# A change to a kernel

A Trainium2 kernel in raw Bass. Each change is traced through the code before it is run; then its result is given, and at the end why.

## The kernel

This version passes the check below.

~~~python
from contextlib import ExitStack
import concourse.bass as bass
import numpy as np
from concourse import mybir
F32 = mybir.dt.float32
BF16 = mybir.dt.bfloat16
F16 = mybir.dt.float16
I32 = mybir.dt.int32
ALU = mybir.AluOpType
ACT = mybir.ActivationFunctionType
AX = mybir.AxisListType
P = 128
B, F, E, U = 2048, 39, 64, 128
D, H1, H2 = 16, 512, 256
TB = 128
NB = 2 * TB
STEPS = B // NB
ROWS = 1000
CH = 8
KP = ROWS // CH
N_ONEHOT = 12
PAIRS = N_ONEHOT // 2
PARTS = 3
J = 3
EG = 22
PITCH = J * EG
KT = J * F
UNITS = EG // 2
ORDER = [(g // 2, g % 2, j) for g in range(EG) for j in range(J) if g + EG * j < E]
QUADS = len(ORDER) // 4
FIRST_OF_UNIT = [min(n for n, o in enumerate(ORDER) if o[0] == u) for u in range(UNITS)] + [E]
SQ = 3
OHR = 3
JOBS = [
    (1, "look", (0, 0)), (1, "look", (0, 1)), (2, "mlp", 0),
    (3, "look", (1, 0)), (3, "look", (1, 1)), (4, "mlp", 1),
    (5, "look", (2, 0)), (5, "look", (2, 1)), (6, "mlp", 2),
    (7, "look", (3, 0)), (7, "look", (3, 1)), (8, "mlp", 3),
    (9, "look", (4, 0)), (9, "look", (4, 1)),
    (10, "look", (5, 0)), (10, "look", (5, 1)),
]
LOOKS = 2 * PAIRS
MLP_READS = [2, 4, 6, 7]
MLPS = MLP_READS[-1]
def build(nc, tables, ids, ids_by_field, dense_t, w_t, w1, b1, w2, b2, w3, out):
    with ExitStack() as ctx:
        def sb(name, shape, dt):
            return ctx.enter_context(nc.sbuf_tensor(name, shape, dt))
        def pb(name, shape, dt):
            return ctx.enter_context(nc.psum_tensor(name, shape, dt))
        def sem(name):
            return ctx.enter_context(nc.semaphore(name))
        x = [sb(f"x{k}", [P, F * PITCH], F32) for k in range(4)]
        x_slots = [t[:, :].rearrange("p (f c) -> p f c", c=PITCH) for t in x]
        idx = [sb(f"idx{k}", [P, F], I32) for k in range(4)]
        idb = sb("idb", [KP, N_ONEHOT, NB], I32)
        idh = [sb(f"idh{k}", [KP, N_ONEHOT, NB], F16) for k in range(2)]
        onehot = [sb(f"onehot{k}", [KP, CH, 2, NB], BF16) for k in range(OHR)]
        shared = sb("shared", [P, max(N_ONEHOT * CH * E, UNITS * 2 * NB)], F32)
        stage = shared[0:KP, 0:N_ONEHOT * CH * E].rearrange("p (f c e) -> p f c e", f=N_ONEHOT, c=CH)
        xt = shared[0:KT, 0:UNITS * 2 * NB].rearrange("p (u g b) -> p u g b", u=UNITS, g=2)
        table = sb("table", [KP, N_ONEHOT, CH, PARTS, E], BF16)
        row_no = sb("row_no", [KP, CH], F32)
        wj = [sb(f"wj{j}", [KT, U], F32) for j in range(J)]
        ident = sb("ident", [P, P], F32)
        ones = sb("ones", [P, P], F32)
        sq = [sb(f"sq{k}", [P, 4 * NB], F32) for k in range(SQ)]
        acc = [sb(f"acc{k}", [P, 4 * NB], F32) for k in range(2)]
        z = [sb(f"z{k}", [P, NB], F32) for k in range(2)]
        dense = sb("dense", [P, B], F32)
        w1z = sb("w1z", [P, H1], F32)
        w1d = sb("w1d", [P, H1], F32)
        w2s = sb("w2s", [P, H1 // P, H2], F32)
        w3s = sb("w3s", [P, H2 // P], F32)
        b1s = sb("b1s", [P, H1 // P], F32)
        b2s = sb("b2s", [P, H2 // P], F32)
        h1 = sb("h1", [P, H1 // P, NB], F32)
        h2 = sb("h2", [P, H2 // P, NB], F32)
        y = [sb(f"y{k}", [1, NB], F32) for k in range(2)]
        delta = [pb(f"delta{k}", [P, 4 * NB], F32) for k in range(2)]
        turned = [pb(f"turned{k}", [P, 2, 2, TB], F32) for k in range(2)]
        side = [pb(f"side{k}", [P, 512], F32) for k in range(2)]
        idx_in = [sem(f"idx_in{k}") for k in range(4)]
        gathered = [sem(f"gathered{k}") for k in range(4)]
        idb_in = sem("idb_in")
        tables_in = [sem(f"tables_in{k}") for k in range(PAIRS)]
        wj_in = sem("wj_in")
        mlp_in = sem("mlp_in")
        stored = [sem(f"stored{k}") for k in range(2)]
        pads_zero = sem("pads_zero")
        ones_set = sem("ones_set")
        wj_zero = sem("wj_zero")
        dense_zero = sem("dense_zero")
        ident_set = sem("ident_set")
        rows_set = sem("rows_set")
        part1 = sem("part1")
        rest1 = sem("rest1")
        part2 = sem("part2")
        split = sem("split")
        cast = sem("cast")
        hot = sem("hot")
        looked = sem("looked")
        filled = sem("filled")
        turned_up = sem("turned_up")
        xt_ready = sem("xt_ready")
        projected = sem("projected")
        squared = sem("squared")
        summed = sem("summed")
        z_ready = sem("z_ready")
        mlp_done = sem("mlp_done")
        mlp_read = sem("mlp_read")
        out_row = out.rearrange("b o -> o b")
        GATHERS = F - N_ONEHOT
        at_units = lambda s: s * UNITS
        at_quads = lambda s: s * QUADS
        at_sums = lambda s: s * (QUADS - 1)
        at_looks = lambda s: (s + 1) * LOOKS
        at_pairs = lambda s: (s + 1) * PAIRS
        at_mlps = lambda s: (s - 1) * 4
        at_reads = lambda s: (s - 1) * MLPS
        def wait(eng, semaphore, value):
            if not isinstance(value, int) or value > 0:
                eng.wait_ge(semaphore, value)
        def supersteps(eng, step, first, last):
            assert (last - first) % 2 == 1
            with eng.Fori(0, (last - first + 1) // 2) as i:
                for k in range(2):
                    step(i * 2 + (first + k), (first + k) % 2)
        with nc.Block() as block:
            @block.sync
            def _(sp):
                def load_idx(s, k):
                    sp.dma_start(idx[k][:, :], ids[bass.ds((s * 2 + k % 2) * TB, TB), :]).then_inc(idx_in[k], 16)
                def load_idb(s):
                    src = ids_by_field[:, bass.ds(s * NB, NB)]
                    sp.dma_start(idb[:, :, :], src.partition_broadcast(KP)).then_inc(idb_in, 16)
                load_idx(0, 0)
                load_idx(0, 1)
                load_idb(0)
                for k in range(PAIRS):
                    for q in (2 * k, 2 * k + 1):
                        sp.dma_start(stage[:, q, :, :], tables[q].rearrange("(p c) e -> p c e", c=CH)).then_inc(tables_in[k], 16)
                load_idx(1, 2)
                load_idx(1, 3)
                sp.wait_ge(cast, 2)
                load_idb(1)
                sp.wait_ge(wj_zero, J)
                for j in range(J):
                    sp.dma_start(wj[j][j:KT:J, :], w_t).then_inc(wj_in, 16)
                sp.dma_start(w1z[:, :], w1[0:P, :]).then_inc(mlp_in, 16)
                sp.wait_ge(dense_zero, 2)
                sp.dma_start(w1d[0:D, :], w1[P:P + D, :]).then_inc(mlp_in, 16)
                sp.dma_start(dense[0:D, :], dense_t).then_inc(mlp_in, 16)
                sp.dma_start(w2s[:, :, :], w2.rearrange("(k p) n -> p k n", p=P)).then_inc(mlp_in, 16)
                with nc.allow_non_contiguous_dma(reason="small vectors, once"):
                    sp.dma_start(w3s[:, :], w3.rearrange("(k p) o -> p (k o)", p=P)).then_inc(mlp_in, 16)
                    sp.dma_start(b1s[:, :], b1.rearrange("(k p) -> p k", p=P)).then_inc(mlp_in, 16)
                    sp.dma_start(b2s[:, :], b2.rearrange("(k p) -> p k", p=P)).then_inc(mlp_in, 16)
                def step(s, p):
                    for k in (2 * p, 2 * p + 1):
                        sp.wait_ge(gathered[k], (s - p) * (8 * GATHERS))
                        load_idx(s, k)
                    sp.wait_ge(cast, s * 2)
                    load_idb(s)
                supersteps(sp, step, 2, STEPS - 1)
                for k in range(2):
                    sp.wait_ge(stored[k], 16 * (STEPS // 2))
            @block.gpsimd
            def _(pool):
                def gather(s, p, first=False):
                    if not first:
                        pool.wait_ge(turned_up, at_units(s - 1))
                    for k in (2 * p, 2 * p + 1):
                        pool.wait_ge(idx_in[k], 16 if first else s * 8 + (16 - 8 * p))
                        if not first:
                            pool.nop(nofuse=True)
                        for f in range(N_ONEHOT, F):
                            pool.indirect_dma_start(
                                x_slots[k][:, f, 0:E], None, tables[f],
                                bass.IndirectOffsetOnAxis(idx[k][:, f:f + 1], 0),
                            ).then_inc(gathered[k], 16)
                pool.iota(row_no[:, :], [[1, CH]], base=0, channel_multiplier=CH,
                          allow_small_or_imprecise_dtypes=True).then_inc(rows_set, 1)
                pool.wait_ge(ones_set, 1)
                pool.affine_select(ident[:, :], ones[:, :], [[-1, P]], ALU.is_equal, 0.0,
                                   base=0, channel_multiplier=1).then_inc(ident_set, 1)
                gather(0, 0, first=True)
                gather(1, 1, first=True)
                supersteps(pool, gather, 2, STEPS - 1)
            @block.tensor
            def _(pe):
                def free_bank(s, n):
                    known = isinstance(s, int)
                    for back in range(3):
                        for m in reversed(range(n if back == 0 else len(JOBS))):
                            kind, what = JOBS[m][1:]
                            there = not known or (s - back >= 1 if kind == "mlp" else -1 <= s - back < STEPS - 1)
                            if m % 2 == n % 2 and there:
                                if kind == "look":
                                    pe.wait_ge(filled, at_looks(s - back) + 2 * what[0] + what[1] + 1)
                                else:
                                    pe.wait_ge(mlp_read, at_reads(s - back) + MLP_READS[what])
                                return
                def look_up(s, n, k, h):
                    free_bank(s, n)
                    if h == 0:
                        pe.wait_ge(hot, at_pairs(s) + k + 1)
                    if isinstance(s, int) and s == -1 and h == 0:
                        pe.wait_ge(split, k + 1)
                    for q in range(2):
                        for c in range(CH):
                            mm = pe.matmul(side[n % 2][:, q * PARTS * E:(q + 1) * PARTS * E],
                                           onehot[k % OHR][:, c, q, h * TB:(h + 1) * TB],
                                           table[:, 2 * k + q, c, :, :].rearrange("p r e -> p (r e)"),
                                           start=c == 0, stop=c == CH - 1)
                    mm.then_inc(looked, 1)
                def mlp(s, n, part, p):
                    if part == 0:
                        pe.wait_ge(z_ready, s)
                    else:
                        pe.wait_ge(mlp_read, at_reads(s) + MLP_READS[part - 1])
                    free_bank(s, n)
                    bank = side[n % 2]
                    if part < 2:
                        for m in range(2):
                            cols = slice((2 * part + m) * P, (2 * part + m + 1) * P)
                            o = bank[:, m * NB:(m + 1) * NB]
                            pe.matmul(o, w1z[:, cols], z[1 - p][:, :], start=True, stop=False)
                            mm = pe.matmul(o, w1d[:, cols], dense[:, bass.ds((s - 1) * NB, NB)],
                                           start=False, stop=True)
                    elif part == 2:
                        for m in range(2):
                            for k in range(H1 // P):
                                mm = pe.matmul(bank[:, m * NB:(m + 1) * NB], w2s[:, k, m * P:(m + 1) * P],
                                               h1[:, k, :], start=k == 0, stop=k == H1 // P - 1)
                    else:
                        for k in range(H2 // P):
                            mm = pe.matmul(bank[0:1, 0:NB], w3s[:, k:k + 1], h2[:, k, :],
                                           start=k == 0, stop=k == H2 // P - 1)
                    mm.then_inc(mlp_done, 1)
                def transpose(s, u, p):
                    if u == 0:
                        for k in (2 * p, 2 * p + 1):
                            pe.wait_ge(gathered[k], (s - p) * (8 * GATHERS) + 16 * GATHERS)
                        pe.wait_ge(filled, at_looks(s))
                    wait(pe, xt_ready, at_units(s) + (u - 1 if u >= 2 else 0))
                    for g in range(2):
                        for h in range(2):
                            e0 = 2 * u + g
                            mm = pe.transpose(turned[u % 2][0:KT, g, h, :], x[2 * p + h][:, e0:e0 + EG * (KT - 1) + 1:EG],
                                              ident[:, :])
                    mm.then_inc(turned_up, 1)
                def project(s, u):
                    pe.wait_ge(xt_ready, at_units(s) + u + 1)
                    for n in range(FIRST_OF_UNIT[u], FIRST_OF_UNIT[u + 1]):
                        _, g, j = ORDER[n]
                        quad = n // 4
                        if n % 4 == 0:
                            wait(pe, squared, at_quads(s) + quad - 1)
                        mm = pe.matmul(delta[quad % 2][:, (n % 4) * NB:(n % 4 + 1) * NB], wj[j][:, :],
                                       xt[:, u, g, :], start=True, stop=True)
                        if n % 4 == 3:
                            mm.then_inc(projected, 1)
                def step(s, p, look=True, run_mlp=True):
                    transpose(s, 0, p)
                    for u in range(UNITS):
                        if u + 1 < UNITS:
                            transpose(s, u + 1, p)
                        project(s, u)
                        for n, (at, kind, what) in enumerate(JOBS):
                            if at == u and kind == "look" and look:
                                look_up(s, n, *what)
                            if at == u and kind == "mlp" and run_mlp:
                                mlp(s, n, what, p)
                pe.wait_ge(pads_zero, 4)
                pe.wait_ge(ident_set, 1)
                for n, (_, kind, what) in enumerate(JOBS):
                    if kind == "look":
                        look_up(-1, n, *what)
                pe.wait_ge(wj_in, 16 * J)
                step(0, 0, run_mlp=False)
                pe.wait_ge(mlp_in, 16 * 7)
                supersteps(pe, step, 1, STEPS - 2)
                step(STEPS - 1, 1, look=False)
                for n, (_, kind, what) in enumerate(JOBS):
                    if kind == "mlp":
                        mlp(STEPS, n, what, 0)
            @block.scalar
            def _(act):
                def cast_ids(s, p, half):
                    cols = slice(0, 4) if half == 0 else slice(4, N_ONEHOT)
                    if half == 0:
                        act.wait_ge(idb_in, s * 16 + 16)
                        wait(act, hot, at_pairs(s - 2))
                    act.activation(idh[p][:, cols, :], idb[:, cols, :], ACT.Copy).then_inc(cast, 1)
                def copy_turned(s, u):
                    act.wait_ge(turned_up, at_units(s) + u + 1)
                    wait(act, projected, at_quads(s - 1) + (FIRST_OF_UNIT[u + 1] - 1) // 4 + 1)
                    act.activation(xt[:, u, :, :], turned[u % 2][0:KT, :, :, :].rearrange("p g h b -> p g (h b)"),
                                   ACT.Copy).then_inc(xt_ready, 1)
                def square(s, quad, p):
                    act.wait_ge(projected, at_quads(s) + quad + 1)
                    if quad == 0:
                        wait(act, z_ready, s - 1)
                        to = acc[p]
                    else:
                        wait(act, summed, at_sums(s) + quad - 1 - (SQ - 1))
                        to = sq[(quad - 1) % SQ]
                    act.activation(to[:, :], delta[quad % 2][:, :], ACT.Square).then_inc(squared, 1)
                def read_mlp(s, n, part, p):
                    act.wait_ge(mlp_done, at_mlps(s) + part + 1)
                    bank = side[n % 2]
                    if part < 3:
                        to, bias = ((h1, b1s), (h1, b1s), (h2, b2s))[part]
                        for m in range(2):
                            k = 2 * part + m if part < 2 else m
                            act.activation(to[:, k, :], bank[:, m * NB:(m + 1) * NB], ACT.Relu,
                                           bias=bias[:, k:k + 1]).then_inc(mlp_read, 1)
                    else:
                        wait(act, stored[1 - p], 8 * (s - 2 + p))
                        act.activation(y[1 - p][:, :], bank[0:1, 0:NB], ACT.Copy).then_inc(mlp_read, 1)
                        act.wait_ge(mlp_read, at_reads(s) + MLPS)
                        act.dma_start(out_row[:, bass.ds((s - 1) * NB, NB)], y[1 - p][:, :]).then_inc(stored[1 - p], 16)
                def step(s, p, look=True, run_mlp=True):
                    copy_turned(s, 0)
                    if look:
                        cast_ids(s + 1, 1 - p, 0)
                    for u in range(UNITS):
                        if u + 1 < UNITS:
                            copy_turned(s, u + 1)
                        if u == 0 and look:
                            cast_ids(s + 1, 1 - p, 1)
                        for quad in range(QUADS):
                            if FIRST_OF_UNIT[u] <= 4 * quad + 3 < FIRST_OF_UNIT[u + 1]:
                                square(s, quad, p)
                        for n, (at, kind, what) in enumerate(JOBS):
                            if at == u and kind == "mlp" and run_mlp:
                                read_mlp(s, n, what, p)
                cast_ids(0, 0, 0)
                cast_ids(0, 0, 1)
                for k in range(PAIRS):
                    pair = slice(2 * k, 2 * k + 2)
                    act.wait_ge(tables_in[k], 32)
                    act.activation(table[:, pair, :, 0, :], stage[:, pair, :, :], ACT.Copy).then_inc(part1, 1)
                    if k:
                        pair = slice(2 * k - 2, 2 * k)
                        act.wait_ge(rest1, k)
                        act.activation(table[:, pair, :, 1, :], stage[:, pair, :, :], ACT.Copy).then_inc(part2, 1)
                act.wait_ge(rest1, PAIRS)
                act.activation(table[:, N_ONEHOT - 2:N_ONEHOT, :, 1, :], stage[:, N_ONEHOT - 2:N_ONEHOT, :, :],
                               ACT.Copy).then_inc(part2, 1)
                step(0, 0, run_mlp=False)
                act.wait_ge(mlp_in, 16 * 7)
                supersteps(act, step, 1, STEPS - 2)
                step(STEPS - 1, 1, look=False)
                for n, (_, kind, what) in enumerate(JOBS):
                    if kind == "mlp":
                        read_mlp(STEPS, n, what, 0)
            @block.vector
            def _(dve):
                def make_hot(s, k, p):
                    dve.wait_ge(cast, (s + 1) * 2 + (1 if 2 * k + 2 <= 4 else 2))
                    wait(dve, looked, at_looks(s) + 2 * (k - OHR) + 2)
                    for c in range(CH):
                        ins = dve.tensor_scalar(onehot[k % OHR][:, c, :, :], idh[p][:, 2 * k:2 * k + 2, :],
                                                row_no[:, c:c + 1], None, ALU.is_equal)
                    ins.then_inc(hot, 1)
                def fill(s, n, k, h, p):
                    dve.wait_ge(looked, at_looks(s) + 2 * k + h + 1)
                    parts = side[n % 2][:, 0:2 * PARTS * E].rearrange("p (q r e) -> p q e r", q=2, r=PARTS)
                    dve.tensor_reduce(x_slots[2 * p + h][:, 2 * k:2 * k + 2, 0:E], parts, AX.X, ALU.add).then_inc(filled, 1)
                def add(s, quad, p):
                    if quad == 0:
                        return
                    dve.wait_ge(squared, at_quads(s) + quad + 1)
                    if quad > 1:
                        dve.wait_ge(summed, at_sums(s) + quad - 1)
                    dve.tensor_tensor(acc[p][:, :], acc[p][:, :], sq[(quad - 1) % SQ][:, :], ALU.add).then_inc(summed, 1)
                    if quad == QUADS - 1:
                        dve.wait_ge(summed, at_sums(s) + quad)
                        dve.tensor_reduce(z[p][:, :], acc[p][:, :].rearrange("p (e b) -> p b e", e=4), AX.X,
                                          ALU.add).then_inc(z_ready, 1)
                def step(s, p, look=True):
                    if look:
                        make_hot(s, 0, 1 - p)
                        make_hot(s, 1, 1 - p)
                    for u in range(UNITS):
                        for quad in range(QUADS):
                            if FIRST_OF_UNIT[u] <= 4 * quad + 3 < FIRST_OF_UNIT[u + 1]:
                                add(s, quad, p)
                        for n, (at, kind, what) in enumerate(JOBS):
                            if at == u and kind == "look" and look:
                                k, h = what
                                fill(s, n, k, h, 1 - p)
                                if h == 1 and k + 2 < PAIRS:
                                    make_hot(s, k + 2, 1 - p)
                dve.memset(ones[:, :], 1.0).then_inc(ones_set, 1)
                for j in range(J):
                    dve.memset(wj[j][:, :], 0.0).then_inc(wj_zero, 1)
                for t in x_slots:
                    dve.memset(t[:, :, E:PITCH], 0.0).then_inc(pads_zero, 1)
                dve.memset(w1d[:, :], 0.0).then_inc(dense_zero, 1)
                dve.memset(dense[:, :], 0.0).then_inc(dense_zero, 1)
                dve.wait_ge(rows_set, 1)
                make_hot(-1, 0, 0)
                make_hot(-1, 1, 0)
                for k in range(PAIRS + 1):
                    if k < PAIRS:
                        pair = slice(2 * k, 2 * k + 2)
                        dve.wait_ge(part1, k + 1)
                        dve.tensor_tensor(stage[:, pair, :, :], stage[:, pair, :, :], table[:, pair, :, 0, :],
                                          ALU.subtract).then_inc(rest1, 1)
                    if k:
                        pair = slice(2 * k - 2, 2 * k)
                        dve.wait_ge(part2, k)
                        dve.tensor_tensor(table[:, pair, :, 2, :], stage[:, pair, :, :], table[:, pair, :, 1, :],
                                          ALU.subtract).then_inc(split, 1)
                for n, (_, kind, what) in enumerate(JOBS):
                    if kind == "look":
                        k, h = what
                        fill(-1, n, k, h, 0)
                        if h == 1 and k + 2 < PAIRS:
                            make_hot(-1, k + 2, 0)
                step(0, 0)
                supersteps(dve, step, 1, STEPS - 2)
                step(STEPS - 1, 1, look=False)
def kernel(**inputs):
    import concourse.bacc as bacc
    from concourse.bass_utils import run_bass_kernel_spmd as run
    nc = bacc.Bacc("TRN2", target_bir_lowering=False, num_devices=1)
    arrays = {}
    def put(name, a):
        a = np.ascontiguousarray(a)
        arrays[name] = a
        return nc.dram_tensor(name, a.shape, mybir.dt.from_np(a.dtype), kind="ExternalInput").ap()
    small = [f for f in range(F) if inputs[f"tbl_{f}"].shape[0] == ROWS][:N_ONEHOT]
    slots = small + [f for f in range(F) if f not in small]
    ids = np.asarray(inputs["ids"])
    tables = [put(f"tbl_{f}", inputs[f"tbl_{f}"]) for f in slots]
    args = [
        put("ids", ids[:, slots]),
        put("ids_by_field", ids[:, small].T),
        put("dense_t", np.asarray(inputs["dense_ctx"]).T),
        put("w_t", np.asarray(inputs["L0_rec_inner_w"])[:, slots].T),
    ]
    args += [put(n, inputs[n]) for n in ("W_top1", "b_top1", "W_top2", "b_top2", "W_top3")]
    out = nc.dram_tensor("out", (B, 1), F32, kind="ExternalOutput").ap()
    build(nc, tables, *args, out)
    r = run(nc, [arrays], core_ids=[0])
    return r.results[0]["out"]
~~~

## The check

Each version is built for the chip and then run in the instruction-level simulator with its race detector on. The run must end, and the outputs must be finite and agree with the reference within bounds. A version can fail by a data race, a semaphore race, a deadlock, NaN or inf, wrong values, a read of memory that it has not written, or a refusal by the build. The simulator fills memory that was never written with NaN and refuses most reads of bytes that still belong to an earlier tile.

## Change 1, to the kernel above

~~~diff
--- before.py
+++ after.py
@@ -5,6 +5,7 @@
 F32 = mybir.dt.float32
 BF16 = mybir.dt.bfloat16
 F16 = mybir.dt.float16
+F32R = mybir.dt.float32r
 I32 = mybir.dt.int32
 ALU = mybir.AluOpType
 ACT = mybir.ActivationFunctionType
@@ -15,11 +16,11 @@
 TB = 128
 NB = 2 * TB
 STEPS = B // NB
-ROWS = 1000
-CH = 8
-KP = ROWS // CH
-N_ONEHOT = 12
-PAIRS = N_ONEHOT // 2
+KP = 125
+PAIR_CH = [8] * 6 + [10]
+PAIRS = len(PAIR_CH)
+N_ONEHOT = 2 * PAIRS
+MAX_CH = max(PAIR_CH)
 PARTS = 3
 J = 3
 EG = 22
@@ -29,16 +30,19 @@
 ORDER = [(g // 2, g % 2, j) for g in range(EG) for j in range(J) if g + EG * j < E]
 QUADS = len(ORDER) // 4
 FIRST_OF_UNIT = [min(n for n, o in enumerate(ORDER) if o[0] == u) for u in range(UNITS)] + [E]
+XR = 4
 SQ = 3
+LAST_IN_RING = lambda n, ring, k: max(m for m in range(n) if m % ring == k)
 OHR = 3
-JOBS = [
-    (1, "look", (0, 0)), (1, "look", (0, 1)), (2, "mlp", 0),
-    (3, "look", (1, 0)), (3, "look", (1, 1)), (4, "mlp", 1),
-    (5, "look", (2, 0)), (5, "look", (2, 1)), (6, "mlp", 2),
-    (7, "look", (3, 0)), (7, "look", (3, 1)), (8, "mlp", 3),
-    (9, "look", (4, 0)), (9, "look", (4, 1)),
-    (10, "look", (5, 0)), (10, "look", (5, 1)),
-]
+STAGES = 4
+PLAN = [(1, 0), (2, 1), (2, "mlp"), (4, 2), (4, "mlp"), (5, 3), (6, "mlp"), (7, 4), (8, "mlp"), (8, 5), (10, 6)]
+JOBS = []
+for _at, _what in PLAN:
+    if _what == "mlp":
+        JOBS.append((_at, "mlp", sum(kind == "mlp" for _, kind, _ in JOBS)))
+    else:
+        JOBS += [(_at, "look", (_what, h)) for h in range(2)]
+assert len(JOBS) % 2 == 0
 LOOKS = 2 * PAIRS
 MLP_READS = [2, 4, 6, 7]
 MLPS = MLP_READS[-1]
@@ -50,33 +54,41 @@
             return ctx.enter_context(nc.psum_tensor(name, shape, dt))
         def sem(name):
             return ctx.enter_context(nc.semaphore(name))
-        x = [sb(f"x{k}", [P, F * PITCH], F32) for k in range(4)]
-        x_slots = [t[:, :].rearrange("p (f c) -> p f c", c=PITCH) for t in x]
+        x_all = sb("x_all", [P, 4, F * PITCH], F32)
+        x = [x_all[:, k, :] for k in range(4)]
+        x_slots = [t.rearrange("p (f c) -> p f c", c=PITCH) for t in x]
+        stage = [x_all[0:KP, 2:4, :].rearrange("p k c -> p (k c)")[:, k * 2 * MAX_CH * E:][:, 0:2 * ch * E]
+                 .rearrange("p (q c e) -> p q c e", q=2, c=ch)
+                 for k, ch in [(n % STAGES, ch) for n, ch in enumerate(PAIR_CH)]]
         idx = [sb(f"idx{k}", [P, F], I32) for k in range(4)]
         idb = sb("idb", [KP, N_ONEHOT, NB], I32)
-        idh = [sb(f"idh{k}", [KP, N_ONEHOT, NB], F16) for k in range(2)]
-        onehot = [sb(f"onehot{k}", [KP, CH, 2, NB], BF16) for k in range(OHR)]
-        shared = sb("shared", [P, max(N_ONEHOT * CH * E, UNITS * 2 * NB)], F32)
-        stage = shared[0:KP, 0:N_ONEHOT * CH * E].rearrange("p (f c e) -> p f c e", f=N_ONEHOT, c=CH)
-        xt = shared[0:KT, 0:UNITS * 2 * NB].rearrange("p (u g b) -> p u g b", u=UNITS, g=2)
-        table = sb("table", [KP, N_ONEHOT, CH, PARTS, E], BF16)
-        row_no = sb("row_no", [KP, CH], F32)
+        idh = sb("idh", [KP, N_ONEHOT, NB], F16)
+        onehot = [sb(f"onehot{k}", [KP, MAX_CH, 2, NB], BF16) for k in range(OHR)]
+        table = [sb(f"table{k}", [KP, 2, ch, PARTS, E], BF16) for k, ch in enumerate(PAIR_CH)]
+        row_no = {ch: sb(f"row_no{ch}", [KP, ch], F32) for ch in sorted(set(PAIR_CH))}
+        xh = sb("xh", [KT, XR, 2, NB], F32R)
+        xl = sb("xl", [KT, XR, 2, NB], F32R)
         wj = [sb(f"wj{j}", [KT, U], F32) for j in range(J)]
+        wjh = [sb(f"wjh{j}", [KT, U], F32R) for j in range(J)]
+        wjl = [sb(f"wjl{j}", [KT, U], F32R) for j in range(J)]
         ident = sb("ident", [P, P], F32)
         ones = sb("ones", [P, P], F32)
         sq = [sb(f"sq{k}", [P, 4 * NB], F32) for k in range(SQ)]
-        acc = [sb(f"acc{k}", [P, 4 * NB], F32) for k in range(2)]
+        acc_all = sb("acc_all", [P, 2, 4 * NB], F32)
+        acc = [acc_all[:, k, :] for k in range(2)]
         z = [sb(f"z{k}", [P, NB], F32) for k in range(2)]
-        dense = sb("dense", [P, B], F32)
+        dense = sb("dense", [P, B], F32R)
+        dense_f = acc_all[0:D, :, :].rearrange("p k c -> p (k c)")
+        y = [sb(f"y{k}", [1, NB], F32) for k in range(2)]
         w1z = sb("w1z", [P, H1], F32)
-        w1d = sb("w1d", [P, H1], F32)
+        w1d = sb("w1d", [P, H1], F32R)
         w2s = sb("w2s", [P, H1 // P, H2], F32)
         w3s = sb("w3s", [P, H2 // P], F32)
         b1s = sb("b1s", [P, H1 // P], F32)
         b2s = sb("b2s", [P, H2 // P], F32)
         h1 = sb("h1", [P, H1 // P, NB], F32)
+        w1d_f = h1[0:D, 0:2, :].rearrange("p k c -> p (k c)")
         h2 = sb("h2", [P, H2 // P, NB], F32)
-        y = [sb(f"y{k}", [1, NB], F32) for k in range(2)]
         delta = [pb(f"delta{k}", [P, 4 * NB], F32) for k in range(2)]
         turned = [pb(f"turned{k}", [P, 2, 2, TB], F32) for k in range(2)]
         side = [pb(f"side{k}", [P, 512], F32) for k in range(2)]
@@ -86,6 +98,7 @@
         tables_in = [sem(f"tables_in{k}") for k in range(PAIRS)]
         wj_in = sem("wj_in")
         mlp_in = sem("mlp_in")
+        rest_in = sem("rest_in")
         stored = [sem(f"stored{k}") for k in range(2)]
         pads_zero = sem("pads_zero")
         ones_set = sem("ones_set")
@@ -102,7 +115,12 @@
         looked = sem("looked")
         filled = sem("filled")
         turned_up = sem("turned_up")
-        xt_ready = sem("xt_ready")
+        xh_ready = sem("xh_ready")
+        xl_ready = sem("xl_ready")
+        dense_high = sem("dense_high")
+        dense_low = sem("dense_low")
+        wj_high = sem("wj_high")
+        wj_low = sem("wj_low")
         projected = sem("projected")
         squared = sem("squared")
         summed = sem("summed")
@@ -137,25 +155,27 @@
                 load_idx(0, 0)
                 load_idx(0, 1)
                 load_idb(0)
-                for k in range(PAIRS):
-                    for q in (2 * k, 2 * k + 1):
-                        sp.dma_start(stage[:, q, :, :], tables[q].rearrange("(p c) e -> p c e", c=CH)).then_inc(tables_in[k], 16)
+                for k, ch in enumerate(PAIR_CH):
+                    if k >= STAGES:
+                        sp.wait_ge(split, k - STAGES + 1)
+                    for q in range(2):
+                        sp.dma_start(stage[k][:, q, :, :], tables[2 * k + q].rearrange("(p c) e -> p c e", c=ch)).then_inc(tables_in[k], 16)
+                    if k == STAGES - 1:
+                        sp.dma_start(dense_f[:, :], dense_t).then_inc(mlp_in, 16)
+                        sp.dma_start(w1d_f[:, :], w1[P:P + D, :]).then_inc(mlp_in, 16)
+                        sp.wait_ge(wj_zero, J)
+                        for j in range(J):
+                            sp.dma_start(wj[j][j:KT:J, :], w_t).then_inc(wj_in, 16)
                 load_idx(1, 2)
                 load_idx(1, 3)
                 sp.wait_ge(cast, 2)
                 load_idb(1)
-                sp.wait_ge(wj_zero, J)
-                for j in range(J):
-                    sp.dma_start(wj[j][j:KT:J, :], w_t).then_inc(wj_in, 16)
-                sp.dma_start(w1z[:, :], w1[0:P, :]).then_inc(mlp_in, 16)
-                sp.wait_ge(dense_zero, 2)
-                sp.dma_start(w1d[0:D, :], w1[P:P + D, :]).then_inc(mlp_in, 16)
-                sp.dma_start(dense[0:D, :], dense_t).then_inc(mlp_in, 16)
-                sp.dma_start(w2s[:, :, :], w2.rearrange("(k p) n -> p k n", p=P)).then_inc(mlp_in, 16)
+                sp.dma_start(w1z[:, :], w1[0:P, :]).then_inc(rest_in, 16)
+                sp.dma_start(w2s[:, :, :], w2.rearrange("(k p) n -> p k n", p=P)).then_inc(rest_in, 16)
                 with nc.allow_non_contiguous_dma(reason="small vectors, once"):
-                    sp.dma_start(w3s[:, :], w3.rearrange("(k p) o -> p (k o)", p=P)).then_inc(mlp_in, 16)
-                    sp.dma_start(b1s[:, :], b1.rearrange("(k p) -> p k", p=P)).then_inc(mlp_in, 16)
-                    sp.dma_start(b2s[:, :], b2.rearrange("(k p) -> p k", p=P)).then_inc(mlp_in, 16)
+                    sp.dma_start(w3s[:, :], w3.rearrange("(k p) o -> p (k o)", p=P)).then_inc(rest_in, 16)
+                    sp.dma_start(b1s[:, :], b1.rearrange("(k p) -> p k", p=P)).then_inc(stored[0], 16)
+                    sp.dma_start(b2s[:, :], b2.rearrange("(k p) -> p k", p=P)).then_inc(stored[1], 16)
                 def step(s, p):
                     for k in (2 * p, 2 * p + 1):
                         sp.wait_ge(gathered[k], (s - p) * (8 * GATHERS))
@@ -164,7 +184,7 @@
                     load_idb(s)
                 supersteps(sp, step, 2, STEPS - 1)
                 for k in range(2):
-                    sp.wait_ge(stored[k], 16 * (STEPS // 2))
+                    sp.wait_ge(stored[k], 16 + 16 * (STEPS // 2))
             @block.gpsimd
             def _(pool):
                 def gather(s, p, first=False):
@@ -179,12 +199,14 @@
                                 x_slots[k][:, f, 0:E], None, tables[f],
                                 bass.IndirectOffsetOnAxis(idx[k][:, f:f + 1], 0),
                             ).then_inc(gathered[k], 16)
-                pool.iota(row_no[:, :], [[1, CH]], base=0, channel_multiplier=CH,
-                          allow_small_or_imprecise_dtypes=True).then_inc(rows_set, 1)
+                for ch, rows in row_no.items():
+                    pool.iota(rows[:, :], [[1, ch]], base=0, channel_multiplier=ch,
+                              allow_small_or_imprecise_dtypes=True).then_inc(rows_set, 1)
                 pool.wait_ge(ones_set, 1)
                 pool.affine_select(ident[:, :], ones[:, :], [[-1, P]], ALU.is_equal, 0.0,
                                    base=0, channel_multiplier=1).then_inc(ident_set, 1)
                 gather(0, 0, first=True)
+                pool.wait_ge(split, PAIRS)
                 gather(1, 1, first=True)
                 supersteps(pool, gather, 2, STEPS - 1)
             @block.tensor
@@ -208,11 +230,11 @@
                     if isinstance(s, int) and s == -1 and h == 0:
                         pe.wait_ge(split, k + 1)
                     for q in range(2):
-                        for c in range(CH):
+                        for c in range(PAIR_CH[k]):
                             mm = pe.matmul(side[n % 2][:, q * PARTS * E:(q + 1) * PARTS * E],
                                            onehot[k % OHR][:, c, q, h * TB:(h + 1) * TB],
-                                           table[:, 2 * k + q, c, :, :].rearrange("p r e -> p (r e)"),
-                                           start=c == 0, stop=c == CH - 1)
+                                           table[k][:, q, c, :, :].rearrange("p r e -> p (r e)"),
+                                           start=c == 0, stop=c == PAIR_CH[k] - 1)
                     mm.then_inc(looked, 1)
                 def mlp(s, n, part, p):
                     if part == 0:
@@ -243,7 +265,7 @@
                         for k in (2 * p, 2 * p + 1):
                             pe.wait_ge(gathered[k], (s - p) * (8 * GATHERS) + 16 * GATHERS)
                         pe.wait_ge(filled, at_looks(s))
-                    wait(pe, xt_ready, at_units(s) + (u - 1 if u >= 2 else 0))
+                    wait(pe, xl_ready, at_units(s) + (u - 1 if u >= 2 else 0))
                     for g in range(2):
                         for h in range(2):
                             e0 = 2 * u + g
@@ -251,14 +273,16 @@
                                               ident[:, :])
                     mm.then_inc(turned_up, 1)
                 def project(s, u):
-                    pe.wait_ge(xt_ready, at_units(s) + u + 1)
+                    pe.wait_ge(xl_ready, at_units(s) + u + 1)
                     for n in range(FIRST_OF_UNIT[u], FIRST_OF_UNIT[u + 1]):
                         _, g, j = ORDER[n]
                         quad = n // 4
                         if n % 4 == 0:
                             wait(pe, squared, at_quads(s) + quad - 1)
-                        mm = pe.matmul(delta[quad % 2][:, (n % 4) * NB:(n % 4 + 1) * NB], wj[j][:, :],
-                                       xt[:, u, g, :], start=True, stop=True)
+                        o = delta[quad % 2][:, (n % 4) * NB:(n % 4 + 1) * NB]
+                        pe.matmul(o, wjh[j][:, :], xh[:, u % XR, g, :], start=True, stop=False)
+                        pe.matmul(o, wjh[j][:, :], xl[:, u % XR, g, :], start=False, stop=False)
+                        mm = pe.matmul(o, wjl[j][:, :], xh[:, u % XR, g, :], start=False, stop=True)
                         if n % 4 == 3:
                             mm.then_inc(projected, 1)
                 def step(s, p, look=True, run_mlp=True):
@@ -272,14 +296,15 @@
                                 look_up(s, n, *what)
                             if at == u and kind == "mlp" and run_mlp:
                                 mlp(s, n, what, p)
-                pe.wait_ge(pads_zero, 4)
                 pe.wait_ge(ident_set, 1)
                 for n, (_, kind, what) in enumerate(JOBS):
                     if kind == "look":
                         look_up(-1, n, *what)
-                pe.wait_ge(wj_in, 16 * J)
+                pe.wait_ge(pads_zero, 4)
+                pe.wait_ge(wj_low, J)
                 step(0, 0, run_mlp=False)
-                pe.wait_ge(mlp_in, 16 * 7)
+                pe.wait_ge(dense_low, 4)
+                pe.wait_ge(rest_in, 16 * 3)
                 supersteps(pe, step, 1, STEPS - 2)
                 step(STEPS - 1, 1, look=False)
                 for n, (_, kind, what) in enumerate(JOBS):
@@ -287,21 +312,23 @@
                         mlp(STEPS, n, what, 0)
             @block.scalar
             def _(act):
-                def cast_ids(s, p, half):
+                def cast_ids(s, half):
                     cols = slice(0, 4) if half == 0 else slice(4, N_ONEHOT)
                     if half == 0:
                         act.wait_ge(idb_in, s * 16 + 16)
-                        wait(act, hot, at_pairs(s - 2))
-                    act.activation(idh[p][:, cols, :], idb[:, cols, :], ACT.Copy).then_inc(cast, 1)
-                def copy_turned(s, u):
+                        wait(act, hot, at_pairs(s - 1))
+                    act.activation(idh[:, cols, :], idb[:, cols, :], ACT.Copy).then_inc(cast, 1)
+                def free_xr(s, u):
+                    last = u - XR if u >= XR else LAST_IN_RING(UNITS, XR, u % XR)
+                    wait(act, projected, at_quads(s if u >= XR else s - 1) + (FIRST_OF_UNIT[last + 1] - 1) // 4 + 1)
+                def high_half(s, u):
                     act.wait_ge(turned_up, at_units(s) + u + 1)
-                    wait(act, projected, at_quads(s - 1) + (FIRST_OF_UNIT[u + 1] - 1) // 4 + 1)
-                    act.activation(xt[:, u, :, :], turned[u % 2][0:KT, :, :, :].rearrange("p g h b -> p g (h b)"),
-                                   ACT.Copy).then_inc(xt_ready, 1)
+                    free_xr(s, u)
+                    act.activation(xh[:, u % XR, :, :], turned[u % 2][0:KT, :, :, :].rearrange("p g h b -> p g (h b)"),
+                                   ACT.Copy).then_inc(xh_ready, 1)
                 def square(s, quad, p):
                     act.wait_ge(projected, at_quads(s) + quad + 1)
                     if quad == 0:
-                        wait(act, z_ready, s - 1)
                         to = acc[p]
                     else:
                         wait(act, summed, at_sums(s) + quad - 1 - (SQ - 1))
@@ -317,40 +344,46 @@
                             act.activation(to[:, k, :], bank[:, m * NB:(m + 1) * NB], ACT.Relu,
                                            bias=bias[:, k:k + 1]).then_inc(mlp_read, 1)
                     else:
-                        wait(act, stored[1 - p], 8 * (s - 2 + p))
+                        act.wait_ge(stored[1 - p], s * 8 + 8 * p)
                         act.activation(y[1 - p][:, :], bank[0:1, 0:NB], ACT.Copy).then_inc(mlp_read, 1)
                         act.wait_ge(mlp_read, at_reads(s) + MLPS)
                         act.dma_start(out_row[:, bass.ds((s - 1) * NB, NB)], y[1 - p][:, :]).then_inc(stored[1 - p], 16)
                 def step(s, p, look=True, run_mlp=True):
-                    copy_turned(s, 0)
+                    high_half(s, 0)
                     if look:
-                        cast_ids(s + 1, 1 - p, 0)
+                        cast_ids(s + 1, 0)
                     for u in range(UNITS):
                         if u + 1 < UNITS:
-                            copy_turned(s, u + 1)
+                            high_half(s, u + 1)
                         if u == 0 and look:
-                            cast_ids(s + 1, 1 - p, 1)
+                            cast_ids(s + 1, 1)
                         for quad in range(QUADS):
                             if FIRST_OF_UNIT[u] <= 4 * quad + 3 < FIRST_OF_UNIT[u + 1]:
                                 square(s, quad, p)
                         for n, (at, kind, what) in enumerate(JOBS):
                             if at == u and kind == "mlp" and run_mlp:
                                 read_mlp(s, n, what, p)
-                cast_ids(0, 0, 0)
-                cast_ids(0, 0, 1)
-                for k in range(PAIRS):
-                    pair = slice(2 * k, 2 * k + 2)
-                    act.wait_ge(tables_in[k], 32)
-                    act.activation(table[:, pair, :, 0, :], stage[:, pair, :, :], ACT.Copy).then_inc(part1, 1)
+                cast_ids(0, 0)
+                cast_ids(0, 1)
+                for k in range(PAIRS + 1):
+                    if k < PAIRS:
+                        act.wait_ge(tables_in[k], 32)
+                        act.activation(table[k][:, :, :, 0, :], stage[k], ACT.Copy).then_inc(part1, 1)
                     if k:
-                        pair = slice(2 * k - 2, 2 * k)
                         act.wait_ge(rest1, k)
-                        act.activation(table[:, pair, :, 1, :], stage[:, pair, :, :], ACT.Copy).then_inc(part2, 1)
-                act.wait_ge(rest1, PAIRS)
-                act.activation(table[:, N_ONEHOT - 2:N_ONEHOT, :, 1, :], stage[:, N_ONEHOT - 2:N_ONEHOT, :, :],
-                               ACT.Copy).then_inc(part2, 1)
+                        act.activation(table[k - 1][:, :, :, 1, :], stage[k - 1], ACT.Copy).then_inc(part2, 1)
+                    if k == STAGES - 1:
+                        act.wait_ge(wj_in, 16 * J)
+                        for j in range(J):
+                            act.activation(wjh[j][:, :], wj[j][:, :], ACT.Copy).then_inc(wj_high, 1)
+                        act.wait_ge(mlp_in, 32)
+                        act.wait_ge(dense_zero, 2)
+                        act.activation(dense[0:D, :], dense_f[:, :], ACT.Copy).then_inc(dense_high, 1)
+                        act.activation(dense[64:64 + D, :], dense_f[:, :], ACT.Copy).then_inc(dense_high, 1)
+                        act.activation(w1d[0:D, :], w1d_f[:, :], ACT.Copy).then_inc(dense_high, 1)
+                        act.activation(w1d[32:32 + D, :], w1d_f[:, :], ACT.Copy).then_inc(dense_high, 1)
                 step(0, 0, run_mlp=False)
-                act.wait_ge(mlp_in, 16 * 7)
+                act.wait_ge(rest_in, 16 * 3)
                 supersteps(act, step, 1, STEPS - 2)
                 step(STEPS - 1, 1, look=False)
                 for n, (_, kind, what) in enumerate(JOBS):
@@ -358,13 +391,21 @@
                         read_mlp(STEPS, n, what, 0)
             @block.vector
             def _(dve):
-                def make_hot(s, k, p):
+                def make_hot(s, k):
                     dve.wait_ge(cast, (s + 1) * 2 + (1 if 2 * k + 2 <= 4 else 2))
-                    wait(dve, looked, at_looks(s) + 2 * (k - OHR) + 2)
-                    for c in range(CH):
-                        ins = dve.tensor_scalar(onehot[k % OHR][:, c, :, :], idh[p][:, 2 * k:2 * k + 2, :],
-                                                row_no[:, c:c + 1], None, ALU.is_equal)
+                    if k >= OHR:
+                        dve.wait_ge(looked, at_looks(s) + 2 * (k - OHR) + 2)
+                    elif not (isinstance(s, int) and s == -1):
+                        dve.wait_ge(looked, at_looks(s - 1) + 2 * LAST_IN_RING(PAIRS, OHR, k) + 2)
+                    ch = PAIR_CH[k]
+                    for c in range(ch):
+                        ins = dve.tensor_scalar(onehot[k % OHR][:, c, :, :], idh[:, 2 * k:2 * k + 2, :],
+                                                row_no[ch][:, c:c + 1], None, ALU.is_equal)
                     ins.then_inc(hot, 1)
+                def low_half(s, u):
+                    dve.wait_ge(xh_ready, at_units(s) + u + 1)
+                    dve.tensor_tensor(xl[:, u % XR, :, :], turned[u % 2][0:KT, :, :, :].rearrange("p g h b -> p g (h b)"),
+                                      xh[:, u % XR, :, :].bitcast(F32), ALU.subtract).then_inc(xl_ready, 1)
                 def fill(s, n, k, h, p):
                     dve.wait_ge(looked, at_looks(s) + 2 * k + h + 1)
                     parts = side[n % 2][:, 0:2 * PARTS * E].rearrange("p (q r e) -> p q e r", q=2, r=PARTS)
@@ -382,9 +423,13 @@
                                           ALU.add).then_inc(z_ready, 1)
                 def step(s, p, look=True):
                     if look:
-                        make_hot(s, 0, 1 - p)
-                        make_hot(s, 1, 1 - p)
+                        make_hot(s, 0)
+                    low_half(s, 0)
+                    if look:
+                        make_hot(s, 1)
                     for u in range(UNITS):
+                        if u + 1 < UNITS:
+                            low_half(s, u + 1)
                         for quad in range(QUADS):
                             if FIRST_OF_UNIT[u] <= 4 * quad + 3 < FIRST_OF_UNIT[u + 1]:
                                 add(s, quad, p)
@@ -393,34 +438,42 @@
                                 k, h = what
                                 fill(s, n, k, h, 1 - p)
                                 if h == 1 and k + 2 < PAIRS:
-                                    make_hot(s, k + 2, 1 - p)
+                                    make_hot(s, k + 2)
                 dve.memset(ones[:, :], 1.0).then_inc(ones_set, 1)
                 for j in range(J):
                     dve.memset(wj[j][:, :], 0.0).then_inc(wj_zero, 1)
-                for t in x_slots:
+                for t in x_slots[0:2]:
                     dve.memset(t[:, :, E:PITCH], 0.0).then_inc(pads_zero, 1)
-                dve.memset(w1d[:, :], 0.0).then_inc(dense_zero, 1)
-                dve.memset(dense[:, :], 0.0).then_inc(dense_zero, 1)
-                dve.wait_ge(rows_set, 1)
-                make_hot(-1, 0, 0)
-                make_hot(-1, 1, 0)
+                dve.memset(w1d[:, :].bitcast(F32), 0.0).then_inc(dense_zero, 1)
+                dve.memset(dense[:, :].bitcast(F32), 0.0).then_inc(dense_zero, 1)
+                dve.wait_ge(rows_set, len(row_no))
+                make_hot(-1, 0)
+                make_hot(-1, 1)
                 for k in range(PAIRS + 1):
                     if k < PAIRS:
-                        pair = slice(2 * k, 2 * k + 2)
                         dve.wait_ge(part1, k + 1)
-                        dve.tensor_tensor(stage[:, pair, :, :], stage[:, pair, :, :], table[:, pair, :, 0, :],
-                                          ALU.subtract).then_inc(rest1, 1)
+                        dve.tensor_tensor(stage[k], stage[k], table[k][:, :, :, 0, :], ALU.subtract).then_inc(rest1, 1)
                     if k:
-                        pair = slice(2 * k - 2, 2 * k)
                         dve.wait_ge(part2, k)
-                        dve.tensor_tensor(table[:, pair, :, 2, :], stage[:, pair, :, :], table[:, pair, :, 1, :],
+                        dve.tensor_tensor(table[k - 1][:, :, :, 2, :], stage[k - 1], table[k - 1][:, :, :, 1, :],
                                           ALU.subtract).then_inc(split, 1)
+                dve.wait_ge(split, PAIRS)
+                for t in x_slots[2:4]:
+                    dve.memset(t[:, :, E:PITCH], 0.0).then_inc(pads_zero, 1)
+                dve.wait_ge(wj_high, J)
+                for j in range(J):
+                    dve.tensor_tensor(wjl[j][:, :], wj[j][:, :], wjh[j][:, :].bitcast(F32), ALU.subtract).then_inc(wj_low, 1)
                 for n, (_, kind, what) in enumerate(JOBS):
                     if kind == "look":
                         k, h = what
                         fill(-1, n, k, h, 0)
                         if h == 1 and k + 2 < PAIRS:
-                            make_hot(-1, k + 2, 0)
+                            make_hot(-1, k + 2)
+                dve.wait_ge(dense_high, 4)
+                for to in (dense[32:32 + D, :], dense[96:96 + D, :]):
+                    dve.tensor_tensor(to, dense_f[:, :], dense[0:D, :].bitcast(F32), ALU.subtract).then_inc(dense_low, 1)
+                for to in (w1d[64:64 + D, :], w1d[96:96 + D, :]):
+                    dve.tensor_tensor(to, w1d_f[:, :], w1d[0:D, :].bitcast(F32), ALU.subtract).then_inc(dense_low, 1)
                 step(0, 0)
                 supersteps(dve, step, 1, STEPS - 2)
                 step(STEPS - 1, 1, look=False)
@@ -433,7 +486,9 @@
         a = np.ascontiguousarray(a)
         arrays[name] = a
         return nc.dram_tensor(name, a.shape, mybir.dt.from_np(a.dtype), kind="ExternalInput").ap()
-    small = [f for f in range(F) if inputs[f"tbl_{f}"].shape[0] == ROWS][:N_ONEHOT]
+    small = []
+    for ch in PAIR_CH:
+        small += [f for f in range(F) if inputs[f"tbl_{f}"].shape[0] == KP * ch and f not in small][:2]
     slots = small + [f for f in range(F) if f not in small]
     ids = np.asarray(inputs["ids"])
     tables = [put(f"tbl_{f}", inputs[f"tbl_{f}"]) for f in slots]
~~~

### Trace

1. The diff in order.
- Constants: `PAIR_CH = [8]*6 + [10]`, 7 pairs, 14 one-hot fields; `XR = 4`, `STAGES = 4`, `JOBS` built from `PLAN`.
- Buffers: `stage` aliases `x_all[:, 2:4]`; `idh` becomes single; `table` per pair; `xt` becomes `xh`/`xl` (float32r); `wjh`/`wjl`; `dense_f` aliases `acc_all`; `w1d_f` aliases `h1`.
- Semaphores: `rest_in`, `xh_ready`, `xl_ready`, `dense_high/low`, `wj_high/low`. The `b1s` and `b2s` loads now increment `stored[0]` and `stored[1]`.
- sync: table loads throttled by `split`; parameter loads split over `mlp_in` and `rest_in`; final wait is `16 + 16 * (STEPS // 2)`.
- gpsimd: two iotas; `gather(1, 1)` waits `split`.
- tensor: three matmuls per projection; new start-up waits.
- scalar: `cast_ids`, `high_half`, split copies; `z_ready` wait removed; `stored` wait renumbered.
- vector: `make_hot` ring, `low_half`, low parts.
- host: `small` selection.

2. Space, in bytes per partition. x_all 41184, idx 624, idb 14336, idh 7168, onehot 30720, tables 36864+7680, row_no 72, xh+xl 16384, wj sets 4608, ident+ones 1024, sq 12288, acc 8192, z 2048, dense 8192, y 2048, w1z+w1d 4096, w2s 4096, small vectors 32, h1 4096, h2 2048. The sum is 207800, against about 208 KiB (212992). It fits.

3. Does `stage` stay inside the x slots? Four slots of 2*10*64 = 1280 words make 5120, and two x slots hold 2*39*66 = 5148. Pair 4 reuses slot 0 after `split >= 1`, and split k follows both the last vector read and, through `part2`, the scalar reads. The slot 2 and 3 pads are memset after `split >= 7`, and `gather(1, 1)` waits the same. The alias is ordered.

4. Single `idh`: `cast_ids(s+1, 0)` waits `hot >= at_pairs(s)` = 7(s+1). For s=0 this is 7, when all seven pairs of batch 0 were read. `make_hot(s, 0)` needs cast 2(s+1)+1, which scalar issues after `high_half(s, 0)`, and that needs only `transpose(s, 0)`. No cycle arises, although vector runs `make_hot(s, 0)` before `low_half(s, 0)`.

5. One-hot ring with 7 pairs and 3 slots: last users of slots 0, 1, 2 are 6, 4, 5. `make_hot(0, 0)` waits `looked >= 14`, `make_hot(0, 1)` waits 10. `make_hot(s, 6)` waits at_looks(s)+8, after pair 3 is read. These cover each slot.

6. `xh`/`xl` ring: 64 projections, six per unit and four in unit 10. `high_half(s, 4)` waits projected at_quads(s)+2, where quad 1 ends at n=7 in unit 1. Tensor has project(1) issued before transpose(4), so this can progress. For u=0..3 the previous users are 8, 9, 10, 7; in step 0 the values are at most 0 and are skipped, and for u=2, s=1 the value is 16. `xl` is written after `xh_ready`, so it inherits that order. `turned[u%2]` is rewritten only once `xl_ready` covers unit u-2, after both readers.

7. Is the removed `z_ready` wait still needed for `acc[p]`? `square(s, 0)` waits `projected`, which waits `xl_ready` of step s, and `low_half(s, 0)` follows the z reduction of step s-1 on vector. The Trainium skill's VectorE queue is strict FIFO (the tensor engine page), and a completed later instruction of that queue stands for the earlier ones. The same chain orders the `dense_low` reads of `dense_f` before `acc[0]` is first written.

8. Side banks: 18 jobs, mlps at n = 4, 7, 10, 13. Even length keeps parity across steps. For an unknown s the first job of parity n finds m=16 or 17, both looks that exist in step 0. For s=8, n=4, back=1 finds the mlp at 10 of step 7. These resolve properly.

9. Operands: `low_half` has one PSUM input and one SBUF input. Dense rows are high, low, high, low at 0, 32, 64, 96; `w1d` rows are high, high, low, low; the sum gives all four products, and remaining rows are zeroed by memset before `dense_zero`. `dense_low` inputs both start at partition 0. Each projection group starts and ends before its neighbour in the bank opens. `w1d_f` is overwritten as `h1` only after `mlp_done`, which follows `dense_low`.

10. Who covers the MLP parameters before their first read? Old code waited `mlp_in >= 16*7`, which included both biases. Now `rest_in` gets w1z, w2s and w3s: 3*16 = 48, and tensor and scalar both wait `16 * 3`. The biases go elsewhere: `sp.dma_start(b1s...).then_inc(stored[0], 16)` and `b2s` to `stored[1]`.

11. Where does scalar wait `stored`? Only in the part 3 branch: `act.wait_ge(stored[1 - p], s * 8 + 8 * p)`. At s=1, p=1 that is `stored[0] >= 16`, met by the b1 load; at s=2, `stored[1] >= 16`; at s=3, `stored[0] >= 32`; at s=8, `stored[1] >= 64` = 16+48. Those counts are consistent for `y`.
But parts 0 and 1 of step 1 read `bias=b1s[:, k:k+1]` and part 2 reads `b2s`, all before that branch. At step 1 part 0 scalar has waited `rest_in >= 48` and `mlp_done`, neither of which follows the b1 DMA.

12. Could another line order it? Tensor waits `z_ready`, `dense_low` and `rest_in`, never `stored`. Sync waits on `gathered` and `cast` afterwards, which say nothing about b1s landing. Its only `stored` wait is at the end. Could queue order serve, since w3s precedes b1s? The bias loads come after the counted ones, and the Trainium skill's DMA page says that completion is not FIFO per issuing engine and that the full semaphore is the ordering available. The `b1s` write and the bias read are therefore unordered. For `b2s`, part 2 of step 1 is equally uncovered, and `stored[1]` is first waited in step 2.

13. Remaining places: start-up has no cycle. Sync's `wj_zero` is met by early memsets; scalar at k=3 waits `wj_in`, issued before sync waits `split`. Whether two 1250-row tables exist is not printed.

14. Forecast: most of the rewrite closes, but the bias loads lost their wait. In simulated time they probably land long before step 1, so values may be right and no NaN need show. The detector should nevertheless report the unordered DMA write of `b1s` against the scalar bias read, a data race on every schedule.

Verdict before the run: it fails with a data race (chance of passing: 5 in 100).

### Result

The version failed with a data race.

~~~text
RaceCondition: Single-core race (core 0)
READ(b1s) without proper synchronization with prior op WRITE(b1s) that updates stored0 to 16, but this READ only waited on stored0 >= 0. The prior op is SDMA packets on HWDGE queue of SP (qSPDynamicHW) engines 0,1,2,3,4,5,6,7,8,9,10,11,12,13,14,15 (#28 on engine 0).
Prior Instruction I-85 :  SP DMACopy out=[dt.float32@b1s_set:[[4, 128], [1, 4], [1, 1]]] in=[dt.float32@b_top1_set:[[1, 128], [128, 4], [1, 1]]] queue=qSPDynamicHW mode=Copy oob_is_err=True cce_op=AluOpType.bypass single_packet=False ant_dge_precooked=True  update:S[stored0]+=16
Current Instruction I-3503 : ACT Activation wait:S[mlp_done]>=R[Activation_tmp_3500] out=[dt.float32@h1_set:[[1024, 128], [1, 256]]] in=[dt.float32@side0_set:[[512, 128], [1, 256]], dt.float32@b1s_set:[[4, 128], [1, 1]], 1, 0] func=ActivationFunctionType.Relu  update:S[mlp_read]++1
~~~

## Trying a fix

Steps 10 to 12 found it: I-85 is the `b1s` load that raises `stored0` to 16, and I-3503 is scalar's first Relu, which had waited `stored0 >= 0`. The `b2s` load on `stored[1]` has the same gap. Scalar must wait for 16 on both before the loop.

~~~diff
--- before.py
+++ after.py
@@ -385,4 +385,6 @@
                 step(0, 0, run_mlp=False)
                 act.wait_ge(rest_in, 16 * 3)
+                for k in range(2):
+                    act.wait_ge(stored[k], 16)
                 supersteps(act, step, 1, STEPS - 2)
                 step(STEPS - 1, 1, look=False)
~~~

Every bias read follows the new waits on scalar, and a count of 16 means the whole load has landed. Scalar's output stores raise both semaphores only afterwards, so the later counts up to 64 and sync's final 80 still hold. Sync issues both bias loads without needing step 1, so no cycle arises. No space is added. What remains is a fault in later steps, or float32r accuracy, that the first race hid. Chance of passing: 88 in 100.

The patched version passed the check.

The pass confirms that the two waits close both bias reads in the simulator; the patched version was not run on a chip. It cures the fault and keeps the change. "Scalar must wait for 16 on both before the loop" is too strong: waits just before the reads, `b2s` only by part 2, would also do. Scalar also keeps its `rest_in` wait, though it reads none of those weights.

## Why change 1 failed

The deciding rule is the Trainium skill's, from its DMA page: a load may be taken as landed only once its full increment has arrived, and completion is not FIFO per issuing engine. Before the change, scalar's one count over all seven parameter loads protected the biases. A chip has the same unordered read; the long gap through step 0 makes a stale bias unlikely (not run).

The trace in hindsight. The trace's forecast was right, by the true cause, and steps 10 to 12 decided it. Step 4 is false where it says that `high_half(s, 0)` needs only `transpose(s, 0)`: from s = 1 on, `free_xr(s, 0)` also waits for `projected` from step s - 1. Every queue issues the work behind that wait during step s - 1, before vector reaches `make_hot(s, 0)`, so the finding of no cycle stands. Step 12's second pair, `b2s` against part 2 of step 1, is real in the code though the message names only `b1s`; the patched version closes it with k = 1. Step 13 left open whether two 1250-row tables exist, which rests on unprinted inputs; the patched version ran to agreeing values, so they likely do.

To carry over. When loads are moved from one counted semaphore to others, list each loaded buffer with its first reader on each engine, and check that this engine's new wait, or a chain of waits that leads to it, comes before that read, not merely somewhere later.
